# A change to a kernel

A Trainium2 kernel in raw Bass. Each change is traced through the code before it is run; then its result is given, and at the end why.

## The inputs

From the reference program:

~~~python
kernel_name = 'mk_gnn_preln_d4_gnn_r8_3b8757'
~~~

The reference program's inputs, by name, type and shape:

~~~text
x: float32 [12500, 32]
src: int32 [400000]
dst: int32 [400000]
edge_attr_3: float32 [400000, 3]
edge_attr_32: float32 [400000, 32]
edge_attr_5: float32 [400000, 5]
edge_weight1: float32 [400000, 1]
L1_gnn_Wq: float32 [32, 32]
L1_gnn_Wk: float32 [32, 32]
L1_gnn_Wv: float32 [32, 32]
L1_gnn_Wo: float32 [32, 32]
L2_gnn_W: float32 [32, 32]
L3_gnn_W: float32 [6, 8, 8]
~~~

## The kernel

This version passes the check below. Parts that the changes do not touch are left out, as marked.

~~~python
from contextlib import ExitStack
import math
import numpy as np
import concourse.bass as bass
from concourse import mybir
F32 = mybir.dt.float32
I32 = mybir.dt.int32
I16 = mybir.dt.int16
BF16 = mybir.dt.bfloat16
F32R = mybir.dt.float32r
ALU = mybir.AluOpType
ACT = mybir.ActivationFunctionType
AX_X = mybir.AxisListType.X
P = 128
D = 32
G = 4
J = 25
CH = D * J
RING = 5
LAYERS = 4
PT = 14
SH = 9
BIG = 1.0e30
H0 = 14
PE_COLS = ((6,) * RING, (4,) * RING, (6,) * RING, (2,) * RING)
PE_MAX = max(max(c) for c in PE_COLS)
BIT_BUFS = (3, 2, 3, 2)
TILE_BUFS = (3, 4, 3, 2)
LN_EPS = 1.0e-5
Z_EPS = 1.0e-6
START = 1
HALF = CH // 2
M_COL, Z_COL = D, D + D // 2
LAYER3_TERMS = [(0, 0), (0, 1)] + [(c, i) for c in (1, 2, 3) for i in (2, 3, 4)] + [(c, 5) for c in range(4, 9)]
def gnn_kernel(nc, x_in, src_c, src_pe, dst_c, dst_w, pattern_c, sh_c, wq, wk, wv, wo, w2, w3,
               c_ones, c_tri, c_group, c_iota, c_half, c_sel, c_expand, c_coupling, c_target, out):
    KT = x_in.shape[1]
    NCH = src_c.shape[0]
    TURNS = NCH // RING
    PIECES = KT // PT
    N_PAD = KT * P
    GE = NCH * CH
    E = G * GE
    PC = PT * D
    H1 = KT // H0
    KEYS = PE_MAX * (NCH + 2)
    assert NCH % RING == 0 and KT % PT == 0 and all(sum(PE_COLS[l]) % b[l] == 0 for l in range(LAYERS) for b in (TILE_BUFS, BIT_BUFS))
    assert all(len(set(PE_COLS[l])) == 1 and PE_COLS[l][0] % TILE_BUFS[l] == 0 for l in range(LAYERS))
    h_table = nc.dram_tensor("h_table", [N_PAD, D], F32, kind="Internal").ap()
    q_table = nc.dram_tensor("q_table", [N_PAD, D], F32, kind="Internal").ap()
    q_edges = nc.dram_tensor("q_edges", [E + N_PAD, D], F32, kind="Internal").ap()
    key_rows = nc.dram_tensor("key_rows", [NCH + 2, PE_MAX * P], I16, kind="Internal").ap()
    sums = nc.dram_tensor("sums", [E, D], F32, kind="Internal").ap()
    attn = nc.dram_tensor("attn", [E, 2 * D], F32, kind="Internal").ap()
    q_chunks = q_edges[0:E, :].rearrange("(c p j) f -> c p (j f)", p=P, j=J)
    sums_chunks = sums.rearrange("(c p j) f -> c p (j f)", p=P, j=J)
    attn_chunks = attn.rearrange("(c p j) f -> c p (j f)", p=P, j=J)
    with ExitStack() as ctx:
        def sb(name, shape, dt=F32):
            return ctx.enter_context(nc.sbuf_tensor(name, shape, dt))
        def sem(name):
            return ctx.enter_context(nc.semaphore(name))
        def sems(name, n=RING):
            return [sem(f"{name}{r}") for r in range(n)]
        xs = sb("xs", [P, KT, D])
        end_row = sb("end_row", [P, KT], I32)
        begin_row = sb("begin_row", [P, KT], I32)
        part_mask = sb("part_mask", [P, 4, KT])
        part_mean = sb("part_mean", [P, 4, KT])
        counts = sb("counts", [P, KT])
        border = sb("border", [P, 3, 2 * D])
        ln = sb("ln", [P, 4, PT])
        aw = sb("aw", [P, 6, PT])
        idx = sb("idx", [P, RING, J], I32)
        first_idx = sb("first_idx", [G, 1], I32)
        first_q = sb("first_q", [G, D])
        rows = sb("rows", [P, RING, CH])
        edge_in = sb("edge_in", [P, RING, CH])
        dwin = sb("dwin", [P, RING, CH + 1], I32)
        outs = sb("outs", [P, RING, 2 * CH])
        node_rows = outs[:, :, :].rearrange("p r c -> p (r c)")
        h_parts = sb("h_parts", [P, 2, KT * D], F32R)
        keys = sb("keys", [P, RING, PE_MAX * P], I16)
        h0_of = sb("h0_of", [P, KEYS], I16)
        h0_mask = sb("h0_mask", [P, PE_MAX, H0])
        tile_rows = sb("tile_rows", [P, H0 * D])
        target = sb("target", [P, H1, 2], I16)
        one_hots = [sb(f"one_hot{b}", [P, H1, P], F32R) for b in range(max(TILE_BUFS))]
        bit_hots = [sb(f"bit_hot{b}", [P, H1, P], BF16)[:, :, :] for b in range(2)]
        work = sb("work", [P, 14, CH])
        (hT, qT, keep, qh, prod, u, d, Z, ph, O, mz_m, mz, nb, s_sb) = (work[:, k, :] for k in range(14))
        one_hot_lo = work[:, 5:7, :].rearrange("p a c -> p (a c)").bitcast(BF16).rearrange("p (j n) -> p j n", n=P)
        one_hot_hi = work[:, 7:9, :].rearrange("p a c -> p (a c)").bitcast(BF16)[:, 0:J * KT]\
            .rearrange("p (j n) -> p j n", n=KT)
        node_work = work[:, 10:14, :].rearrange("p a c -> p (a c)")[:, 0:6 * PC].rearrange("p (a c) -> p a c", c=PC)
        h_new, nT, nt = node_work[:, 0:2, :], node_work[:, 2:4, :], node_work[:, 4:6, :]
        mx = sb("mx", [P, CH + 1])
        carry = sb("carry", [P, 4])
        sh_parts, shT = u[:, 0:CH // 2].bitcast(BF16), u[:, CH // 2:CH].bitcast(BF16)
        sh_rest = d[:, 0:J * SH].rearrange("p (j c) -> p j c", c=SH)
        rise = qT
        weighted = [qT, qh, prod]
        bit_hots.append(nb[:, 0:H1 * P // 2].bitcast(BF16).rearrange("p (h n) -> p h n", n=P))
        spare = work[:, 13, 6 * PC - 3 * CH:CH]
        dst_t = spare[:, 0:RING * J].bitcast(I32).rearrange("p (r j) -> p r j", j=J)
        dst_parts = spare[:, RING * J:RING * J + 2 * J].bitcast(I32).rearrange("p (a j) -> p a j", j=J)
        dst_pairs = spare[:, RING * J + 2 * J:RING * J + 4 * J].bitcast(I16).rearrange("p (a j b) -> p a j b", j=J, b=2)
        part_bias = hT[:, 0:4 * KT].rearrange("p (a k) -> p a k", k=KT)
        ones, tri = mx[:, 0:P], mx[:, P:2 * P]
        group_ones = sb("group_ones", [P, P])
        iota = sb("iota", [P, P], I16)
        half = sb("half", [P, 3])
        sel = sb("sel", [P, SH, P], BF16)
        staged = [0]
        def stage(parts, *shape):
            n = int(np.prod(shape))
            at, staged[0] = staged[0], staged[0] + n
            flat = node_rows[0:parts, at:at + n]
            return flat if len(shape) == 1 else flat.rearrange("p (a b) -> p a b", b=shape[1])
        sel_f = stage(P, SH * P)
        expand = stage(8, P)
        coupling = stage(P, len(LAYER3_TERMS), D)
        eps = sb("eps", [P, 1])
        w_in = stage(D, 4, D)
        w_t = stage(D, 3, D)
        w_t_wide = stage(D, 2, P)
        w3_in = stage(8, 6, 8)
        w3_wide = stage(8, 6, D)
        w3_full = stage(P, 6, D)
        t_sum = stage(P, SH, D)
        t_tmp = stage(P, D)
        early = work[:, 2:10, :].rearrange("p a c -> p (a c)")[:, 0:6 * KEYS].rearrange("p (a k) -> p a k", a=3)
        src_i, src_f = [early[:, k, :].bitcast(I32) for k in (0, 1)], [early[:, k, :] for k in (2, 1)]
        key_i16 = stage(P, -(-KEYS // 2)).bitcast(I16)[:, 0:KEYS]
        bd_q = sb("bd_q", [P, P])
        bd_vo = sb("bd_vo", [P, P])
        bd_w2 = sb("bd_w2", [P, P])
        bd_t = sb("bd_t", [P, SH, P])
        banks = [ctx.enter_context(nc.psum_tensor(f"bank{b}", [P, 512], F32)) for b in range(6)]
        bcast = banks[0:3]
        tile_banks = banks[3:6] + banks[0:2]
        node_ps = banks[5]
        acc = ctx.enter_context(nc.psum_tensor("acc", [P, 2, 512], F32))
        consts_loaded, weights_loaded, x_loaded = sem("consts_loaded"), sem("weights_loaded"), sem("x_loaded")
        zeros_ready, q_zeroed = sem("zeros_ready"), sem("q_zeroed")
        idx_loaded, dwin_loaded, edge_loaded = sems("idx_loaded"), sems("dwin_loaded"), sems("edge_loaded")
        dst_loaded = sems("dst_loaded")
        rows_gathered = [sems(f"rows_gathered{a}_") for a in range(2)]
        chunk_begun = sem("chunk_begun")
        parts_ready, keys_ready, keys_stored, keys_loaded = sem("parts_ready"), sem("keys_ready"), sem("keys_stored"), sems("keys_loaded")
        one_hot_made, one_hot_cast, tile_ready, tile_used, picked = sem("one_hot_made"), sem("one_hot_cast"), sem("tile_ready"), sem("tile_used"), sem("picked")
        rows_used, edge_used, keep_ready = sems("rows_used"), sems("edge_used"), sems("keep_ready")
        outs_ready, outs_stored = sems("outs_ready"), sems("outs_stored")
        one_hot_ready, counts_ready, counts_added = sem("one_hot_ready"), sem("counts_ready"), sem("counts_added")
        prod_ready, score_ready, score_copied, nb_ready = sem("prod_ready"), sem("score_ready"), sem("score_copied"), sem("nb_ready")
        decay_in, decay_ready, p_in, p_ready = sem("decay_in"), sem("decay_ready"), sem("p_in"), sem("p_ready")
        mx_ready, rise_ready, mz_m_ready = sem("mx_ready"), sem("rise_ready"), sem("mz_m_ready")
        shT_ready = sem("shT_ready")
        bcast_ready, weighted_ready, weighted_used = sems("bcast_ready", 3), sems("weighted_ready", 3), sems("weighted_used", 3)
        msg_copied = sem("msg_copied")
        mask_made = sem("mask_made")
        step = sem("step")
        h_ready, h_stored = sem("h_ready"), sems("h_stored", 2)
        q_ready, q_stored, q_scattered = sem("q_ready"), sem("q_stored"), sem("q_scattered")
        first_loaded, first_gathered, first_stored = sem("first_loaded"), sem("first_gathered"), sem("first_stored")
        node_index_ready, node_gathered = sem("node_index_ready"), sems("node_gathered", PIECES)
        border_loaded = sem("border_loaded")
        prep_lhs, prep_ps = sem("prep_lhs"), sem("prep_ps")
        var_ready, std_ready = sem("var_ready"), sem("std_ready")
        part_in, part_exp = sem("part_in"), sem("part_exp")
        mix_in, mix_ps, mix_out = sem("mix_in"), sem("mix_ps"), sem("mix_out")
        x_ready, x_stored = sem("x_ready"), sem("x_stored")
        block = ctx.enter_context(nc.Block())
        def use(l, t, more=0):
            return t + (l * TURNS + 1 + more)
        def gathers(l, t, r):
            each = 16 * (J - PE_COLS[l][r])
            return t * each + (each + (16 * TURNS * (J - PE_COLS[l - 2][r]) if l >= 2 else 0))
        per_turn = [sum(c) for c in PE_COLS]
        tile_base = [sum(TURNS * per_turn[k] + PE_COLS[k][0] for k in range(l)) for l in range(LAYERS + 1)]
        def first_tile(l, chunk):
            return chunk // RING * per_turn[l] + sum(PE_COLS[l][0:chunk % RING])
        def tiles(l, chunk, which):
            return [first_tile(l, chunk) + q for q in which if q < PE_COLS[l][chunk % RING]]
        def place(l, i):
            chunk = max(c for c in range(3 * RING) if first_tile(l, c) <= i)
            return chunk, i - first_tile(l, chunk)
        one_hot_base = [tile_base[l] + sum(TILE_BUFS[0:l]) for l in range(LAYERS + 1)]
        def tile_no(base, l, t, i):
            return base[l] + i if t is None else t * per_turn[l] + (base[l] + i)
        def keys_use(l, t, chunk):
            n = l * (TURNS + (1 if chunk % RING < 2 else 0)) + chunk // RING + 1
            return n if t is None else t + n
        def chunk_no(l, t, r, more=0):
            return t * RING + (l * NCH + r + 1 + more)
        @block.sync
        def _(sp):
            sp.dma_start(xs[:, :, :], x_in).then_inc(x_loaded, 16)
            sp.dma_start(src_i[0], src_pe).then_inc(consts_loaded, 16)
            for tile, const in ((ones, c_ones), (tri, c_tri), (group_ones, c_group), (iota, c_iota), (half, c_half),
                                (expand, c_expand)):
                sp.dma_start(tile[:, :], const).then_inc(consts_loaded, 16)
            sp.dma_start(sel_f, c_sel).then_inc(consts_loaded, 16)
            sp.dma_start(coupling[:, :, :], c_coupling).then_inc(consts_loaded, 16)
            sp.dma_start(target[:, :, :], c_target).then_inc(consts_loaded, 16)
            for n, w in enumerate((wq, wk, wv, wo)):
                sp.dma_start(w_in[:, n, :], w).then_inc(weights_loaded, 16)
            sp.dma_start(w3_in[:, :, :], w3.rearrange("n i o -> i n o")).then_inc(weights_loaded, 16)
            sp.wait_ge(zeros_ready, 1)
            for g in range(G):
                sp.dma_start(bd_w2[D * g:D * g + D, D * g:D * g + D], w2).then_inc(weights_loaded, 16)
            sp.dma_start(first_idx[:, :], dst_c[0, 0:P:D, 0:1], allow_slow_non_contiguous=True).then_inc(first_loaded, 16)
            def store_h(n):
                q = n % PIECES
                sp.wait_ge(h_ready, n + 1)
                sp.dma_start(h_table[q * PT * P:(q + 1) * PT * P, :].rearrange("(k p) f -> p k f", p=P),
                             h_new[:, n % 2, :].rearrange("p (k f) -> p k f", f=D)).then_inc(h_stored[n % 2], 16)
            for q in range(PIECES):
                store_h(q)
            sp.wait_ge(keys_ready, 1)
            sp.dma_start(key_rows.rearrange("c k -> (c k)").rearrange("(p n) -> p n", p=P), key_i16).then_inc(keys_stored, 16)
            def load_keys(l, t, chunk):
                n = PE_COLS[l][chunk % RING] * P
                c = bass.ds(chunk if t is None else t * RING + chunk, 1)
                sp.dma_start(keys[:, chunk % RING, 0:n], key_rows[c, PE_MAX * P - n:PE_MAX * P].broadcast_to([P, n]))\
                    .then_inc(keys_loaded[chunk % RING], 16)
            for l in range(LAYERS):
                if l == 0:
                    sp.wait_ge(keys_stored, 16)
                else:
                    sp.wait_ge(one_hot_made, one_hot_base[l] + START)
                load_keys(l, None, 0)
                load_keys(l, None, 1)
                with sp.Fori(0, TURNS) as t:
                    for r in range(RING):
                        c = bass.ds(t * RING + r, 1)
                        sp.wait_ge(rows_used[r], use(l, t, START - 1))
                        sp.dma_start(idx[:, r, :], src_c[c].rearrange("o p j -> (o p) j")).then_inc(idx_loaded[r], 16)
                        sp.wait_ge(keep_ready[r], use(l, t, START - 1))
                        for g in range(G):
                            sp.dma_start(dwin[D * g:D * g + D, r, :],
                                         dst_w[c, g, :].broadcast_to([D, CH + 1])).then_inc(dwin_loaded[r], 16)
                        if l == 0:
                            sp.dma_start(edge_in[:, r, :], pattern_c[c].rearrange("o p c -> (o p) c")).then_inc(edge_loaded[r], 16)
                            sp.wait_ge(one_hot_ready, t * RING + START)
                            sp.dma_start(dst_t[:, r, :], dst_c[c].rearrange("o p j -> (o p) j")).then_inc(dst_loaded[r], 16)
                        if l == 1:
                            sp.wait_ge(first_stored, 16)
                            sp.wait_ge(edge_used[r], t + START)
                            sp.dma_start(edge_in[:, r, :], q_chunks[c].rearrange("o p c -> (o p) c")).then_inc(edge_loaded[r], 16)
                        if l == 3:
                            sp.wait_ge(edge_used[r], t + (TURNS + START))
                            sp.dma_start(edge_in[:, r, 0:J * SH], sh_c[c].rearrange("o p c -> (o p) c")).then_inc(edge_loaded[r], 16)
                        sp.wait_ge(one_hot_made, tile_no(one_hot_base, l, t, first_tile(l, max(r - 2, 0)) + START))
                        load_keys(l, t, r + 2)
                if l == 3:
                    sp.wait_ge(edge_used[0], 2 * TURNS + START)
                    sp.dma_start(edge_in[:, 0, 0:J * SH], sh_c[NCH]).then_inc(edge_loaded[0], 16)
                for r in range(RING):
                    sp.wait_ge(outs_stored[r], 16 * (l + 1) * TURNS + START)
                if l == 1:
                    last = attn_chunks[NCH - 1:NCH, D - 1:3 * D:D, (J - 1) * 2 * D:J * 2 * D]
                    sp.dma_start(border[:, :, :], last.broadcast_to([P, 3, 2 * D])).then_inc(border_loaded, 16)
                else:
                    last = sums_chunks[NCH - 1:NCH, D - 1:3 * D:D, (J - 1) * D:J * D]
                    sp.dma_start(border[:, :, 0:D], last.broadcast_to([P, 3, D])).then_inc(border_loaded, 16)
                for q in range(PIECES):
                    if l < LAYERS - 1:
                        store_h((l + 1) * PIECES + q)
                    if l == 0:
                        sp.wait_ge(q_ready, q + 1)
                        sp.dma_start(q_table[q * PT * P:(q + 1) * PT * P, :].rearrange("(k p) f -> p k f", p=P),
                                     node_rows[:, q * PC:(q + 1) * PC].rearrange("p (k f) -> p k f", f=D)).then_inc(q_stored, 16)
                    if l == LAYERS - 1:
                        sp.wait_ge(x_ready, q + 1)
                        sp.dma_start(out[:, q * PT:(q + 1) * PT, :], xs[:, q * PT:(q + 1) * PT, :]).then_inc(x_stored, 16)
            sp.wait_ge(x_stored, 16 * PIECES)
        @block.gpsimd
        def _(pool):
            for l in range(LAYERS):
                if l == 1:
                    pool.wait_ge(q_zeroed, 16 * TURNS)
                    for q in range(PIECES):
                        pool.wait_ge(q_ready, q + 1)
                        for k in range(q * PT, (q + 1) * PT):
                            nc.gpsimd.indirect_dma_start(
                                out=q_edges[:, :], out_offset=bass.IndirectOffsetOnAxis(ap=begin_row[:, k:k + 1], axis=0),
                                in_=node_rows[:, k * D:(k + 1) * D], in_offset=None).then_inc(q_scattered, 16)
                    pool.wait_ge(first_loaded, 16)
                    pool.wait_ge(q_stored, 16 * PIECES)
                    nc.gpsimd.indirect_dma_start(
                        out=first_q[:, :], out_offset=None, in_=q_table[:, :],
                        in_offset=bass.IndirectOffsetOnAxis(ap=first_idx[:, :], axis=0)).then_inc(first_gathered, 16)
                    pool.wait_ge(first_gathered, 16)
                    pool.wait_ge(q_scattered, 16 * KT)
                    pool.dma_start(q_chunks[0, 0:P:D, 0:D], first_q[:, :]).then_inc(first_stored, 16)
                for a in range(2):
                    pool.wait_ge(h_stored[a], 16 * ((PIECES * (l + 1) + 1 - a) // 2))
                with pool.Fori(0, TURNS) as t:
                    for r in range(RING):
                        pool.wait_ge(rows_used[r], use(l, t, START - 1))
                        pool.wait_ge(idx_loaded[r], use(l, t) * 16)
                        pool.sem_inc(chunk_begun, 1)
                        for j in range(J - PE_COLS[l][r]):
                            nc.gpsimd.indirect_dma_start(
                                out=rows[:, r, j * D:(j + 1) * D], out_offset=None, in_=h_table[:, :],
                                in_offset=bass.IndirectOffsetOnAxis(ap=idx[:, r, j:j + 1], axis=0)).then_inc(rows_gathered[l % 2][r], 16)
                if l == 0:
                    pool.wait_ge(node_index_ready, 1)
                for r in range(RING):
                    pool.wait_ge(outs_stored[r], 16 * (l + 1) * TURNS + START)
                table, width = (attn, 2 * D) if l == 1 else (sums, D)
                for k in range(KT):
                    nc.gpsimd.indirect_dma_start(
                        out=node_rows[:, k * width:(k + 1) * width], out_offset=None, in_=table[:, :],
                        in_offset=bass.IndirectOffsetOnAxis(ap=end_row[:, k:k + 1], axis=0)).then_inc(node_gathered[k // PT], 16)
        @block.scalar
        def _(act):
            for s in (*outs_stored, score_copied, msg_copied):
                act.sem_inc(s, START)
            def std(n):
                act.wait_ge(var_ready, n + 1)
                nc.scalar.activation(ln[:, 2, :], ln[:, 1, :], ACT.Sqrt, bias=eps[:, :], scale=1.0 / D).then_inc(std_ready, 1)
            def mix_copy(n, scale):
                act.wait_ge(mix_ps, n + 1)
                nc.scalar.activation(nT[:, 1, :], node_ps[:, 0:PC], ACT.Copy, scale=scale).then_inc(mix_out, 1)
            def store(l, t, r, chunks, width):
                act.wait_ge(outs_ready[r], use(l, t))
                act.dma_start(chunks[bass.ds(t * RING + r, 1)].rearrange("o p c -> (o p) c"),
                              outs[:, r, 0:width]).then_inc(outs_stored[r], 16)
            def cast_one_hot(l, t, i):
                act.wait_ge(one_hot_made, tile_no(one_hot_base, l, t, i + 1 + START))
                nc.scalar.activation(one_hots[i % TILE_BUFS[l]][:, :, :], bit_hots[i % BIT_BUFS[l]], ACT.Copy).then_inc(one_hot_cast, 1)
            def cast_first(l):
                for i in range(PE_COLS[l][0] + TILE_BUFS[l]):
                    cast_one_hot(l, None, i)
            def cast_next(l, t, r, which):
                for i in tiles(l, r + 1, which):
                    cast_one_hot(l, t, i + TILE_BUFS[l])
            for q in range(PIECES):
                std(q)
            act.wait_ge(zeros_ready, 1)
            cast_first(0)
            with act.Fori(0, TURNS) as t:
                act.dma_start(q_edges[bass.ds(t * (RING * P * J), RING * P * J), :].rearrange("(p r a) f -> p r (a f)", p=P, r=RING),
                              qT.unsqueeze(1).broadcast_to([P, RING, CH])).then_inc(q_zeroed, 16)
                for r in range(RING):
                    cast_next(0, t, r, range(PE_MAX))
                    store(0, t, r, sums_chunks, CH)
            for q in range(PIECES):
                std(PIECES + q)
                mix_copy(q, float(D) ** -0.5)
            cast_first(1)
            with act.Fori(0, TURNS) as t:
                for r in range(RING):
                    n = chunk_no(0, t, r)
# ... lines 357 to 367 left out
                    nc.scalar.activation(u, u, ACT.Exp, scale=-1.0).then_inc(decay_ready, 1)
                    nc.scalar.activation(mz_m, mx[:, 1:CH + 1], ACT.Copy, scale=half[:, 0:1]).then_inc(mz_m_ready, 1)
                    cast_next(1, t, r, range(2, PE_MAX))
                    store(1, t, r, attn_chunks, 2 * CH)
# ... lines 372 to 376 left out
            cast_first(2)
            with act.Fori(0, TURNS) as t:
                for r in range(RING):
                    cast_next(2, t, r, range(PE_MAX))
# ... lines 381 to 384 left out
            cast_first(3)
            with act.Fori(0, TURNS) as t:
                for r in range(RING):
                    cast_next(3, t, r, range(PE_MAX))
# ... lines 389 to 392 left out
        def _(pe):
            for s in weighted_used:
                pe.sem_inc(s, START)
            pe.wait_ge(prep_lhs, 1)
            nc.tensor.matmul(acc[:, 0, 0:D], w_t_wide[:, 0, :], w_t[:, 1, :], start=True, stop=True)
            nc.tensor.matmul(acc[:, 0, D:2 * D], w_t_wide[:, 1, :], w_in[:, 3, :], start=True, stop=True)
            nc.tensor.matmul(acc[:, 1, 0:6 * D], expand[:, :], w3_wide[:, :, :], start=True, stop=True).then_inc(prep_ps, 1)
            def tile_at(base, l, c, i):
                return base[l] + i if c is None else c * PE_COLS[l][0] + (base[l] + i)
            def gather_tile(l, c, i):
                b = i % TILE_BUFS[l]
                pe.wait_ge(one_hot_cast, tile_at(one_hot_base, l, c, i + 1))
                if c is not None or i >= TILE_BUFS[l]:
                    pe.wait_ge(tile_used, tile_at(tile_base, l, c, i + 1 - TILE_BUFS[l]))
                for h1 in range(H1):
                    for part in range(2):
                        last = nc.tensor.matmul(tile_banks[b][:, 0:H0 * D], one_hots[b][:, h1, :],
                                                h_parts[:, part, h1 * H0 * D:(h1 + 1) * H0 * D],
                                                start=(h1 == 0 and part == 0), stop=(h1 == H1 - 1 and part == 1))
                last.then_inc(tile_ready, 1)
            def gather_first(l):
                pe.wait_ge(parts_ready, PIECES * (l + 1))
                for i in range(PE_COLS[l][0]):
                    gather_tile(l, None, i)
            def gather_next(l, c, which):
                for q in which:
                    gather_tile(l, c, PE_COLS[l][0] + q)
            pe.wait_ge(prep_lhs, 2)
            gather_first(0)
            with pe.Fori(0, NCH) as c:
                gather_next(0, c, range(2))
                pe.wait_ge(one_hot_ready, c + (1 + START))
                pe.wait_ge(counts_added, c + START)
                for j in range(J):
                    last = nc.tensor.matmul(acc[:, 0, 0:KT], one_hot_lo[:, j, :], one_hot_hi[:, j, :],
                                            start=(j == 0), stop=(j == J - 1))
                last.then_inc(counts_ready, 1)
                gather_next(0, c, range(2, PE_COLS[0][0]))
            pe.wait_ge(counts_added, NCH + START)
            nc.tensor.matmul(acc[:, 0, 0:KT], tri[:, :], counts[:, :], start=True, stop=True)
            nc.tensor.matmul(acc[:, 1, 0:KT], ones, counts[:, :], start=True, stop=True).then_inc(prep_ps, 1)
            def mix(n, weight):
                pe.wait_ge(mix_in, n + 1)
                nc.tensor.matmul(node_ps[:, 0:PC], weight[:, :], nT[:, 0, :], start=True, stop=True).then_inc(mix_ps, 1)
            for q in range(PIECES):
                mix(q, bd_q)
            gather_first(1)
            with pe.Fori(0, NCH) as c:
                gather_next(1, c, range(PE_COLS[1][0]))
                pe.wait_ge(prod_ready, c + 1)
                pe.wait_ge(score_copied, c + START)
                for a in range(2):
                    last = nc.tensor.matmul(acc[:, a, 0:HALF], group_ones[:, :], prod[:, a * HALF:(a + 1) * HALF],
                                            start=True, stop=True)
                last.then_inc(score_ready, 1)
            for q in range(PIECES):
                mix(PIECES + q, bd_vo)
            gather_first(2)
            with pe.Fori(0, NCH) as c:
                gather_next(2, c, range(PE_COLS[2][0]))
            for q in range(PIECES):
                mix(2 * PIECES + q, bd_w2)
            def spread(c, n):
                pe.wait_ge(weighted_ready[n % 3], c * 6 + (n // 3 + START))
                if n == 0:
                    pe.wait_ge(shT_ready, c + 1)
                half_n = slice((n % 2) * HALF, (n % 2 + 1) * HALF)
                nc.tensor.matmul(bcast[n % 3][:, 0:HALF], sel[:, n // 2, :], shT[:, half_n],
                                 start=True, stop=True).then_inc(bcast_ready[n % 3], 1)
            def couple(c, n):
                pe.wait_ge(weighted_ready[n % 3], c * 6 + (n // 3 + 1 + START))
                if n == 0:
                    pe.wait_ge(msg_copied, c + START)
                nc.tensor.matmul(acc[:, n % 2, 0:HALF], bd_t[:, n // 2, :], weighted[n % 3][:, 0:HALF],
                                 start=(n // 2 == 0), stop=(n // 2 == SH - 1)).then_inc(weighted_used[n % 3], 1)
            gather_first(3)
            with pe.Fori(0, NCH) as c:
                gather_next(3, c, range(1))
                for n in range(3):
                    spread(c, n)
                gather_next(3, c, range(1, TILE_BUFS[3]))
                for n in range(2 * SH):
                    couple(c, n)
                    if n == SH - 2:
                        gather_next(3, c, range(TILE_BUFS[3], PE_COLS[3][0]))
                    if n + 3 < 2 * SH:
                        spread(c, n + 3)
        @block.vector
        def _(v):
            for s in (*rows_used, *keep_ready, *edge_used, *weighted_ready, one_hot_ready, one_hot_made, counts_added):
                v.sem_inc(s, START)
            steps = [0]
            def link(ins):
                steps[0] += 1
                ins.then_inc(step, 1)
                v.wait_ge(step, steps[0])
            def by_edge(ap):
                return ap.rearrange("p (i j) -> p j i", j=J)
            def pairs(ap):
                return ap.rearrange("p a (n b) -> p a n b", b=2)
            def spread_over(ap, n):
                return ap.unsqueeze(2).broadcast_to([P, ap.shape[1], n])
            nc.vector.memset(bd_w2[:, :], 0.0)
            link(nc.vector.memset(qT, 0.0))
# ... lines 497 to 502 left out
            def layer_norm(n, q):
# ... lines 504 to 520 left out
                link(nc.vector.tensor_copy(high, h))
                nc.vector.tensor_tensor(low, h, high, ALU.subtract).then_inc(parts_ready, 1)
                v.wait_ge(parts_ready, n + 1)
            v.wait_ge(x_loaded, 16)
            for q in range(PIECES):
# ... lines 526 to 539 left out
            def make_one_hot(l, t, i):
                chunk, q = place(l, i)
                v.wait_ge(keys_loaded[chunk % RING], keys_use(l, t, chunk) * 16)
                by_pair = [P, H1, P // 2, 2]
                if t is not None or one_hot_base[l] + i >= BIT_BUFS[l]:
                    v.wait_ge(one_hot_cast, tile_no(one_hot_base, l, t, i + 1 - BIT_BUFS[l]))
                nc.vector.tensor_tensor(pairs(bit_hots[i % BIT_BUFS[l]]),
                                        pairs(keys[:, chunk % RING, q * P:(q + 1) * P].unsqueeze(1)).broadcast_to(by_pair),
                                        target[:, :, :].unsqueeze(2).broadcast_to(by_pair), ALU.is_equal).then_inc(one_hot_made, 1)
            def mask_h0(l, t, chunk):
                n = PE_COLS[l][chunk % RING]
                at = chunk * PE_MAX + PE_MAX - n
                of = h0_of[:, bass.ds(at if t is None else t * (RING * PE_MAX) + at, n)]
                nc.vector.tensor_tensor(h0_mask[:, 0:n, :], of.unsqueeze(2).broadcast_to([P, n, H0]),
                                        iota[:, 0:H0].unsqueeze(1).broadcast_to([P, n, H0]), ALU.is_equal).then_inc(mask_made, 1)
            def pick(l, t, i):
                (chunk, q), b = place(l, i), i % TILE_BUFS[l]
                if q == 0:
                    mask_h0(l, t, chunk)
                    v.wait_ge(mask_made, (t * RING if t is not None else 0) + (l * (NCH + 1) + chunk + 1))
                v.wait_ge(tile_ready, tile_no(tile_base, l, t, i + 1))
                if t is not None or tile_base[l] + i > 0:
# ... lines 562 to 566 left out
                v.wait_ge(tile_used, tile_no(tile_base, l, t, i + 1))
                j = J - PE_COLS[l][chunk % RING] + q
                nc.vector.reduce_sum(rows[:, chunk % RING, j * D:(j + 1) * D], tile_rows[:, :].rearrange("p (h f) -> p f h", f=D),
                                     axis=AX_X).then_inc(picked, 1)
            def pick_first(l):
                for i in range(TILE_BUFS[l]):
                    make_one_hot(l, None, i)
                for i in range(PE_COLS[l][0]):
                    pick(l, None, i)
            def pick_next(l, t, r, which):
                for i in tiles(l, r + 1, which):
                    pick(l, t, i)
            def wait_rows(l, t, r):
                v.wait_ge(rows_gathered[l % 2][r], gathers(l, t, r))
                v.wait_ge(picked, tile_no(tile_base, l, t, first_tile(l, r + 1)))
            v.wait_ge(weights_loaded, (5 + G) * 16)
# ... lines 583 to 586 left out
            for k in range(3):
                last = nc.vector.tensor_copy(w3_wide[:, :, 8 + k:D:3], w3_in[:, :, :])
            link(last)
            for n, m in ((0, 0), (1, 2)):
                last = nc.vector.tensor_copy(w_t_wide[:, n, :].rearrange("p (g f) -> p g f", g=G),
                                             w_t[:, m:m + 1, :].broadcast_to([D, G, D]))
            last.then_inc(prep_lhs, 1)
            v.wait_ge(prep_ps, 1)
            for g in range(G):
# ... lines 596 to 600 left out
            for n, (c, i) in enumerate(LAYER3_TERMS):
                to = t_tmp[:, :] if c in seen else t_sum[:, c, :]
                link(nc.vector.tensor_tensor(to, w3_full[:, i, :], coupling[:, n, :], ALU.mult))
                if c in seen:
                    link(nc.vector.tensor_tensor(t_sum[:, c, :], t_sum[:, c, :], t_tmp[:, :], ALU.add))
                seen.add(c)
            for g in range(G):
                q = slice(D * g, D * g + D)
                last = nc.vector.tensor_copy(bd_t[q, :, q], t_sum[q, :, :])
            link(last)
            nc.vector.memset(aw[:, :, :], 0.0).then_inc(prep_lhs, 1)
            def start_chunk(l, t, r):
                v.wait_ge(dwin_loaded[r], use(l, t) * (16 * G))
                nc.vector.tensor_tensor(keep, dwin[:, r, 1:CH + 1], dwin[:, r, 0:CH], ALU.is_equal).then_inc(keep_ready[r], 1)
            pick_first(0)
            steps0 = steps[0]
            per_chunk = 5
            with v.Fori(0, TURNS) as t:
                for r in range(RING):
                    at = [0]
                    def then(ins, r=r, at=at, t=t):
                        at[0] += 1
                        ins.then_inc(step, 1)
                        v.wait_ge(step, t * (RING * per_chunk) + (steps0 + r * per_chunk + at[0]))
# ... lines 625 to 629 left out
                    for to, of, n in ((one_hot_lo, 0, P), (one_hot_hi, 1, KT)):
                        last = nc.vector.tensor_tensor(pairs(to), dst_pairs[:, of, :, :].unsqueeze(2).broadcast_to([P, J, n // 2, 2]),
                                                       pairs(iota[:, 0:n].unsqueeze(1)).broadcast_to([P, J, n // 2, 2]), ALU.is_equal)
                    last.then_inc(one_hot_ready, 1)
                    pick_next(0, t, r, range(2))
                    wait_rows(0, t, r)
# ... lines 636 to 643 left out
                    pick_next(0, t, r, range(4, 5))
                    v.wait_ge(outs_stored[r], t * 16 + (0 * TURNS * 16 + START))
                    nc.vector.transpose(outs[:, r, 0:CH], by_edge(O)).then_inc(outs_ready[r], 1)
                    pick_next(0, t, r, range(5, PE_MAX))
# ... lines 648 to 650 left out
                    assert at[0] == per_chunk
            steps[0] += NCH * per_chunk
            v.wait_ge(prep_ps, 2)
            A = [work[:, k, 0:KT] for k in (2, 3, 4, 5, 6, 7, 8, 9)]
# ... lines 655 to 671 left out
            def row_of(edge):
                link(nc.vector.tensor_scalar(grp, edge, float(GE) - 0.5, None, ALU.is_gt))
                for g in range(2, G):
                    link(nc.vector.tensor_scalar(a, edge, float(g * GE) - 0.5, None, ALU.is_gt))
                    link(nc.vector.tensor_tensor(grp, grp, a, ALU.add))
                link(nc.vector.scalar_tensor_tensor(out=edge, in0=grp, scalar=-float(GE), in1=edge, op0=ALU.mult, op1=ALU.add))
                link(nc.vector.tensor_scalar(a, edge, 1.0 / CH, 0.5 / CH - 0.5, ALU.mult, ALU.add))
                link(nc.vector.tensor_scalar(a, a, 2.0 ** 23 + 2.0 ** 22, None, ALU.add))
                link(nc.vector.tensor_scalar(a, a, -(2.0 ** 23 + 2.0 ** 22), None, ALU.add))
                link(nc.vector.scalar_tensor_tensor(out=edge, in0=a, scalar=float((G - 1) * CH), in1=edge, op0=ALU.mult, op1=ALU.add))
                link(nc.vector.scalar_tensor_tensor(out=edge, in0=grp, scalar=float(CH), in1=edge, op0=ALU.mult, op1=ALU.add))
# ... lines 683 to 695 left out
            def piece(q, width=D, at=0):
                return node_rows[:, q * PT * width:(q + 1) * PT * width].rearrange("p (k f) -> p k f", f=width)[:, :, at:at + D]
            agg = nt[:, 0, :].rearrange("p (k f) -> p k f", f=D)
            part = nt[:, 1, :].rearrange("p (k f) -> p k f", f=D)
            def parts_sum(rows_of_piece, weights):
                link(nc.vector.tensor_tensor(agg, rows_of_piece, spread_over(weights[:, 0, :], D), ALU.mult))
                for g in range(3):
                    link(nc.vector.tensor_tensor(part, spread_over(weights[:, g + 1, :], D),
                                                 border[:, g:g + 1, 0:D].broadcast_to([P, PT, D]), ALU.mult))
                    link(nc.vector.tensor_tensor(agg, agg, part, ALU.add))
            def mixed(n, rows_in, rows_out):
                nc.vector.transpose(nT[:, 0, :], rows_in).then_inc(mix_in, 1)
                v.wait_ge(mix_out, n + 1)
                return nc.vector.transpose(rows_out, nT[:, 1, :])
            def add_h(summand, q):
                high, low = (h_parts[:, k, q * PC:(q + 1) * PC] for k in range(2))
                link(nc.vector.tensor_tensor(nT[:, 0, :], high, low, ALU.add))
                link(nc.vector.tensor_tensor(agg, summand, nT[:, 0, :].rearrange("p (k f) -> p k f", f=D), ALU.add))
            def node_start(l, q):
                if q == 0:
                    v.wait_ge(border_loaded, 16 * (l + 1))
                    v.wait_ge(one_hot_cast, one_hot_base[l + 1])
                v.wait_ge(node_gathered[q], 16 * PT * (l + 1))
                return xs[:, q * PT:(q + 1) * PT, :], slice(q * PT, (q + 1) * PT)
            for q in range(PIECES):
                x, ks = node_start(0, q)
# ... lines 722 to 731 left out
            per_chunk1 = 10
            with v.Fori(0, TURNS) as t:
                for r in range(RING):
                    at = [0]
                    def then(ins, r=r, at=at, t=t):
                        at[0] += 1
                        ins.then_inc(step, 1)
                        v.wait_ge(step, t * (RING * per_chunk1) + (steps1 + r * per_chunk1 + at[0]))
# ... lines 740 to 764 left out
                    then(nc.vector.tensor_copy(mx[:, 0:1], mx[:, CH:CH + 1]))
                    then(nc.vector.scalar_tensor_tensor(out=mz, in0=Z, scalar=half[:, 1:2], in1=mz_m, op0=ALU.mult, op1=ALU.add))
                    v.wait_ge(outs_stored[r], t * 16 + (1 * TURNS * 16 + START))
                    row = outs[:, r, :].rearrange("p (j f) -> p j f", j=J)
                    then(nc.vector.transpose(row[:, :, 0:D], by_edge(O)))
                    nc.vector.transpose(row[:, :, D:2 * D], by_edge(mz)).then_inc(outs_ready[r], 1)
                    assert at[0] == per_chunk1
            steps[0] += NCH * per_chunk1
            link(nc.vector.tensor_scalar(part_bias, part_mask[:, :, :], BIG, -BIG, ALU.mult, ALU.add))
            for q in range(PIECES):
# ... lines 775 to 799 left out
            def plain_chunk(l, t, r, messages, then):
                then(nc.vector.tensor_tensor_scan(O, keep, messages, carry[:, 3:4], ALU.mult, ALU.add))
                then(nc.vector.tensor_copy(carry[:, 3:4], O[:, CH - 1:CH]))
                v.wait_ge(outs_stored[r], t * 16 + (l * TURNS * 16 + START))
                nc.vector.transpose(outs[:, r, 0:CH], by_edge(O)).then_inc(outs_ready[r], 1)
                v.wait_ge(outs_ready[r], use(l, t))
# ... lines 806 to 808 left out
            per_chunk2 = 2
            with v.Fori(0, TURNS) as t:
                for r in range(RING):
                    at = [0]
                    def then(ins, r=r, at=at, t=t):
                        at[0] += 1
                        ins.then_inc(step, 1)
                        v.wait_ge(step, t * (RING * per_chunk2) + (steps2 + r * per_chunk2 + at[0]))
# ... lines 817 to 822 left out
                    assert at[0] == per_chunk2
            steps[0] += NCH * per_chunk2
            for q in range(PIECES):
                x, ks = node_start(2, q)
# ... lines 827 to 833 left out
            def split_sh(t, r, then):
                r1 = (r + 1) % RING
                v.wait_ge(edge_loaded[r1], 16 * (2 * TURNS + 1) if t is None else (t + (2 * TURNS + 1 + (r + 1) // RING)) * 16)
                sh_f = edge_in[:, r1, 0:J * SH].rearrange("p (j c) -> p j c", c=SH)
                then(nc.vector.tensor_copy(sh3[:, :, 0:SH], sh_f))
                nc.vector.tensor_tensor(sh_rest, sh_f, sh3[:, :, 0:SH], ALU.subtract).then_inc(edge_used[r1], 1)
                v.wait_ge(edge_used[r1], TURNS + 1 + START if t is None else t + (TURNS + 1 + (r + 1) // RING + START))
                then(nc.vector.tensor_copy(sh3[:, :, SH:2 * SH], sh_rest))
                then(nc.vector.tensor_tensor(sh3[:, :, 2 * SH:3 * SH], sh_rest, sh3[:, :, SH:2 * SH], ALU.subtract))
                if t is not None:
                    v.wait_ge(bcast_ready[2], t * (6 * RING) + 6 * (r + 1))
                nc.vector.transpose(by_edge(shT), sh_parts).then_inc(shT_ready, 1)
            split_sh(None, -1, link)
            pick_first(3)
            pick_after = [[(2 * SH * (k + 1)) // (n + 1) for k in range(n)] for n in PE_COLS[3]]
            steps3 = steps[0]
            per_chunk3 = 5
            with v.Fori(0, TURNS) as t:
                for r in range(RING):
                    at = [0]
                    def then(ins, r=r, at=at, t=t):
                        at[0] += 1
                        ins.then_inc(step, 1)
                        v.wait_ge(step, t * (RING * per_chunk3) + (steps3 + r * per_chunk3 + at[0]))
# ... lines 858 to 872 left out
                    assert at[0] == per_chunk3
            steps[0] += NCH * per_chunk3
            for q in range(PIECES):
                x, ks = node_start(3, q)
# ... lines 877 to 879 left out
def coupling_coefficients():
    f = math.factorial
    def coefficient(j1, m1, j2, m2, j3, m3):
        if m3 != m1 + m2:
            return 0.0
        pref = (2 * j3 + 1) * f(j3 + j1 - j2) * f(j3 - j1 + j2) * f(j1 + j2 - j3) / f(j1 + j2 + j3 + 1)
        pref *= f(j3 + m3) * f(j3 - m3) * f(j1 - m1) * f(j1 + m1) * f(j2 - m2) * f(j2 + m2)
        s = 0.0
        for k in range(max(0, j2 - j3 - m1, j1 + m2 - j3), min(j1 + j2 - j3, j1 - m1, j2 + m2) + 1):
            s += (-1) ** k / (f(k) * f(j1 + j2 - j3 - k) * f(j1 - m1 - k) * f(j2 + m2 - k)
                              * f(j3 - j2 + m1 + k) * f(j3 - j1 - m2 + k))
        return math.sqrt(pref) * s
    def complex_cg(l1, l2, l3):
        C = np.zeros((2 * l1 + 1, 2 * l2 + 1, 2 * l3 + 1), np.complex128)
        for m1 in range(-l1, l1 + 1):
            for m2 in range(-l2, l2 + 1):
                if -l3 <= m1 + m2 <= l3:
                    C[m1 + l1, m2 + l2, m1 + m2 + l3] = coefficient(l1, m1, l2, m2, l3, m1 + m2)
        return C
    def to_real(l):
        q = np.zeros((2 * l + 1, 2 * l + 1), np.complex128)
        for m in range(-l, 0):
            q[l + m, l + abs(m)] = 1 / np.sqrt(2)
            q[l + m, l - abs(m)] = -1j / np.sqrt(2)
        q[l, l] = 1.0
        for m in range(1, l + 1):
            q[l + m, l + abs(m)] = (-1) ** m / np.sqrt(2)
            q[l + m, l - abs(m)] = 1j * (-1) ** m / np.sqrt(2)
        return (-1j) ** l * q
    found = []
    for l1, l2, l3 in ((0, 0, 0), (0, 1, 1), (1, 0, 1), (1, 1, 0), (1, 1, 1), (2, 1, 1)):
        C = np.einsum("ij,kl,mn,ikn->jlm", to_real(l1), to_real(l2), np.conj(to_real(l3)).T, complex_cg(l1, l2, l3)).real
        found.append(((l1, l2, l3), (C / np.linalg.norm(C)).astype(np.float32)))
    return found
def constants(KT):
    mul = D // 4
# ... lines 916 to 935 left out
    half[:, 2] = p
    return {
        "c_ones": np.ones((P, P), np.float32),
        "c_tri": (p[:, None] <= p[None]).astype(np.float32),
# ... lines 940 to 947 left out
_INS = ("x_in", "src_c", "src_pe", "dst_c", "dst_w", "pattern_c", "sh_c", "wq", "wk", "wv", "wo", "w2", "w3",
        "c_ones", "c_tri", "c_group", "c_iota", "c_half", "c_sel", "c_expand", "c_coupling", "c_target")
def laid_out(a):
    n, e = a["x"].shape[0], a["src"].shape[0]
    KT = -(-n // (P * PT)) * PT
    NCH = e // (G * CH)
    assert NCH * G * CH == e and NCH % RING == 0
    def by_chunk(edges):
        return edges.reshape(G, NCH, D, J, -1).transpose(1, 0, 2, 3, 4).reshape(NCH, P, -1)
    dst = a["dst"]
    before = np.concatenate([np.full(1, -1, dst.dtype), dst[:-1]]).reshape(G, NCH, CH)[:, :, :1]
    windows = np.concatenate([before, dst.reshape(G, NCH, CH)], axis=2).transpose(1, 0, 2)
    sh = np.concatenate([a["edge_weight1"], a["edge_attr_3"], a["edge_attr_5"]], axis=1)
    sh_c = by_chunk(sh)
    src_c = by_chunk(a["src"])
    pe_cols = np.concatenate([src_c, src_c, src_c])[0:NCH + 2, :, J - PE_MAX:J]
    src_pe = np.concatenate([pe_cols.transpose(0, 2, 1).reshape(P, -1), pe_cols.transpose(1, 0, 2).reshape(P, -1)], axis=1)
    x = np.concatenate([a["x"], np.zeros((KT * P - n, D), a["x"].dtype)])
# ... lines 966 to 971 left out
    }
    return {name: np.ascontiguousarray(laid[name]) for name in _INS}
def kernel(**inputs):
    import concourse.bacc as bacc
    from concourse.bass_utils import run_bass_kernel_spmd
    arrays = laid_out({name: np.asarray(a) for name, a in inputs.items()})
    n = inputs["x"].shape[0]
    nc = bacc.Bacc("TRN2", target_bir_lowering=False, num_devices=1)
    args = [nc.dram_tensor(name, a.shape, mybir.dt.from_np(a.dtype), kind="ExternalInput").ap() for name, a in arrays.items()]
    args.append(nc.dram_tensor("out", arrays["x_in"].shape, F32, kind="ExternalOutput").ap())
    gnn_kernel(nc, *args)
    result = run_bass_kernel_spmd(nc, [arrays], core_ids=[0])
    y = result.results[0]["out"]
    return y.transpose(1, 0, 2).reshape(-1, D)[:n]
~~~

## The check

Each version is built for the chip and then run in the instruction-level simulator with its race detector on. The run must end, and the outputs must be finite and agree with the reference within bounds. A version can fail by a data race, a semaphore race, a deadlock, NaN or inf, wrong values, a read of memory that it has not written, or a refusal by the build. The simulator fills memory that was never written with NaN and refuses most reads of bytes that still belong to an earlier tile.

## Change 1, to the kernel above

~~~diff
--- before.py
+++ after.py
@@ -30,6 +30,7 @@
 Z_EPS = 1.0e-6
 START = 1
 HALF = CH // 2
+IN_FLIGHT = 7
 M_COL, Z_COL = D, D + D // 2
 LAYER3_TERMS = [(0, 0), (0, 1)] + [(c, i) for c in (1, 2, 3) for i in (2, 3, 4)] + [(c, 5) for c in range(4, 9)]
 def gnn_kernel(nc, x_in, src_c, src_pe, dst_c, dst_w, pattern_c, sh_c, wq, wk, wv, wo, w2, w3,
@@ -173,9 +174,9 @@
         block = ctx.enter_context(nc.Block())
         def use(l, t, more=0):
             return t + (l * TURNS + 1 + more)
-        def gathers(l, t, r):
+        def gathers(l, t, r, more=0):
             each = 16 * (J - PE_COLS[l][r])
-            return t * each + (each + (16 * TURNS * (J - PE_COLS[l - 2][r]) if l >= 2 else 0))
+            return t * each + (each + more + (16 * TURNS * (J - PE_COLS[l - 2][r]) if l >= 2 else 0))
         per_turn = [sum(c) for c in PE_COLS]
         tile_base = [sum(TURNS * per_turn[k] + PE_COLS[k][0] for k in range(l)) for l in range(LAYERS + 1)]
         def first_tile(l, chunk):
@@ -301,7 +302,12 @@
                         pool.wait_ge(rows_used[r], use(l, t, START - 1))
                         pool.wait_ge(idx_loaded[r], use(l, t) * 16)
                         pool.sem_inc(chunk_begun, 1)
-                        for j in range(J - PE_COLS[l][r]):
+                        n = J - PE_COLS[l][r]
+                        for j in range(n):
+                            if j >= IN_FLIGHT:
+                                pool.wait_ge(rows_gathered[l % 2][r], gathers(l, t, r, 16 * (j + 1 - IN_FLIGHT - n)))
+                            elif r > 0:
+                                pool.wait_ge(rows_gathered[l % 2][r - 1], gathers(l, t, r - 1, 16 * (j + 1 - IN_FLIGHT)))
                             nc.gpsimd.indirect_dma_start(
                                 out=rows[:, r, j * D:(j + 1) * D], out_offset=None, in_=h_table[:, :],
                                 in_offset=bass.IndirectOffsetOnAxis(ap=idx[:, r, j:j + 1], axis=0)).then_inc(rows_gathered[l % 2][r], 16)
~~~

### Trace

1. Hunks in order.
 - Hunk 1 adds the constant `IN_FLIGHT = 7`.
 - Hunk 2 gives `gathers` a `more` term, default 0, added to the wait value for `rows_gathered`.
 - Hunk 3, in the gather loop of `@block.gpsimd`, names `n = J - PE_COLS[l][r]`. It adds a wait before each gather: on `rows_gathered[l % 2][r]` for `j >= 7`, and on `rows_gathered[l % 2][r - 1]` for `j < 7` with `r > 0`. No buffer, bank, shape or index changes.

2. `IN_FLIGHT` and `n`: is a name shadowed? In the pool function no later line reads an `n` from elsewhere; the tail loops use `k`, `r`. `IN_FLIGHT` is defined at module level. Nothing is disturbed.

3. `gathers` with `more=0` for the vector caller `v.wait_ge(rows_gathered[l % 2][r], gathers(l, t, r))`: for l=0, each = 16*(25-6) = 304, so the value stays 304*t + 304. For l=2 it adds 16*TURNS*19, the total of layer 0. The consumer's wait is unchanged and still demands every gather of the turn.

4. Values of the new waits, l=0, t=0, r=0, n=19. For j=0..6 there is no wait. At j=7, more = 16*(8-7-19) = -288, so the wait is for 304-288 = 16, with seven gathers issued. At j=8 it is 32, with eight issued. At j=18 it is 16*12 = 192, with 18 issued. For r=1: j=0 waits on semaphore 0 for 304-96 = 208 (13 of 19), j=6 waits for 304 (all). At t=3, r=0, j=7 the value is 912+16 = 928.

5. Can a wait ask for a count never issued? In-slot waits ask for j-6 gathers when j are issued; cross-slot waits ask for at most n of slot r-1, all issued in the preceding `r` body. For l=3, n=23: j=22 waits for 16 gathers of 22 issued. For l=2 the layer-0 base is included, and parity 1 takes its base from layer 1. All waits lie after the matching issues, so a deadlock is ruled out by these counts. Every constant is at least 16, so no negative value arises at t=0.

6. Which increments can meet the wait for 16 at j=7? Seven gathers, j=0..6, each carry `.then_inc(rows_gathered[l % 2][r], 16)`. With r=0 no wait stands between them, so all seven can be in flight. The Trainium skill's DMA page states that two in-flight DMAs sharing one semaphore can jointly fill a count: each engine posts its own +1, and `sem >= 16*(k+1)` can pass before DMA k has landed. Nothing orders DMAs over the 16 engines, and Pool issue order is not completion order. The value 16 may therefore come from gather 0, from gather 3, or from parts of several.

7. Does an ordering elsewhere select one increment? The waits in front, `rows_used[r]` and `idx_loaded[r]`, order the turn against the consumer and the index load, not gather against gather. At j=8 the wait for 32 is made with gathers 0..7 outstanding except for a count of 16, whose owner is undetermined. The same holds at each later j, and at r>0 for 208 through 288 on slot r-1. Only the j=6 cross-slot wait asks for the full total and is unambiguous.

8. Does wrong data follow? The waits guard no bytes: each gather writes its own columns `rows[:, r, j*D:(j+1)*D]`, and the vector engine reads after the full 304. Data races and wrong values do not arise from this. The fault would be in the semaphore use itself: a wait whose threshold is met by any of several unordered increments.

9. How do the printed waits elsewhere use DMA semaphores? `node_gathered[q]` has one semaphore per piece and is waited at 16*PT*(l+1), a full group. `q_scattered` is waited at 16*KT, its total. `dwin_loaded` is waited at 16*G per turn, all four loads. `h_stored` is split by parity. None of these gives an example that a partial threshold over in-flight DMAs is accepted; how the detector treats a wait that protects no memory is not shown.

10. Neighbours on Pool: `pool.sem_inc(chunk_begun, 1)` still precedes the loop, and nothing was removed. A wait by Pool on a register-valued threshold is the form used at `rows_used` already. The left-out vector lines consume `rows` behind `wait_rows`; they need no guess here.

11. Weighing: counts are reachable, bytes are untouched, and deadlock closes. The remaining finding is the partial threshold at j=7 of the first chunk, met by any of seven unordered gathers, present from the first turn. The forecast is a semaphore race reported there; the main doubt is whether the detector treats gathers on one Pool queue as completing in order, in which case the version would pass.

Verdict before the run: it fails with a semaphore race (chance of passing: 27 in 100).

### Result

The version failed with a semaphore race.

~~~text
SemaphoreRace: Pool (I-1150) waits for semaphore $125 rows_gathered0_0 >= 16, which can be met by Pool (I-1125) (incremented it to 16) and also by Pool (I-1143) (incremented it to 112): on hardware the wait may pass after either.
~~~

## Trying a fix

Step 6 found it: `rows_gathered0_0 >= 16` is the `j == 7` wait of slot 0, and I-1125 (to 16) and I-1143 (to 112, the seventh increment) both meet it. A repair can wait for everything issued, in both the in-slot wait and its cross-slot twin, 208 of 304.

~~~diff
--- before.py
+++ after.py
@@ -305,11 +305,10 @@
                         n = J - PE_COLS[l][r]
                         for j in range(n):
-                            if j >= IN_FLIGHT:
-                                pool.wait_ge(rows_gathered[l % 2][r], gathers(l, t, r, 16 * (j + 1 - IN_FLIGHT - n)))
-                            elif r > 0:
-                                pool.wait_ge(rows_gathered[l % 2][r - 1], gathers(l, t, r - 1, 16 * (j + 1 - IN_FLIGHT)))
+                            if j > 0 and j % IN_FLIGHT == 0:
+                                pool.wait_ge(rows_gathered[l % 2][r], gathers(l, t, r, 16 * (j - n)))
                             nc.gpsimd.indirect_dma_start(
                                 out=rows[:, r, j * D:(j + 1) * D], out_offset=None, in_=h_table[:, :],
                                 in_offset=bass.IndirectOffsetOnAxis(ap=idx[:, r, j:j + 1], axis=0)).then_inc(rows_gathered[l % 2][r], 16)
+                        pool.wait_ge(rows_gathered[l % 2][r], gathers(l, t, r))
                 if l == 0:
                     pool.wait_ge(node_index_ready, 1)
~~~

At `j` 7 and 14 (and 21 in layer 3) the wait counts all gathers issued on that semaphore, and a full wait ends each chunk. Later increments follow the wait in Pool order, so no uncounted one can meet it. At most seven gathers remain in flight, also over the turn edge. In layer 0 the values are 112, 224 and 304, all reachable, so no deadlock follows. The remaining risk is a second fault hidden so far. Chance of passing: 93 in 100.

The patched version passed the check.

The run confirms that full-count waits clear the race and that no second fault shows in the simulator; the patched version was not run on a chip. The patch cures the fault and keeps the cap of seven. It gives up the sliding window: Pool drains each batch, and each chunk before the next, so gathers of neighbouring chunks no longer overlap. Waiting for everything issued is one repair, not the only one: a wait may leave increments uncounted where they are ordered after the wait or after the counted ones. The layer 0 values 112, 224 and 304 are those of the first turn; each later turn adds 304.

## Why change 1 failed

For a wait for at least a count of DMAs in flight, an increment left uncounted is safe only when it is ordered after the wait or after the increments that the wait counted. The uncounted gathers issued ahead of the partial waits were ordered after neither. The message names one of them, the seventh of slot 0, beside the first.

Before the change no wait stood between the gathers of a chunk, and `rows_gathered` was waited on only at the full total. A chip would likely suffer no wrong data: the early pass would only loosen the cap.

The trace in hindsight. The forecast was right. Step 6 decided it, with the wait at `j = 7` and seven gathers in flight. The values of steps 4 and 5 and the full total that step 7 finds at `j = 6` across slots hold on a recount.

Step 9 left open "how the detector treats a wait that protects no memory", and step 11 doubted whether gathers on one Pool queue count as ordered. The result settles both for this checker: such a wait is still reported, and queue order does not excuse it. Step 10 set aside the unprinted vector lines, which the finding did not need.

To carry over. When a change limits DMAs in flight by waiting for part of a count, check whether several outstanding DMAs increment that semaphore. If they do, a partial threshold identifies none of them, even where the wait protects no data, unless the increments left uncounted are ordered after the wait or after those it counted.
